# A change to a kernel

A Trainium2 kernel in Tile for eight cores. Each change is traced through the code before it is run; then its result is given, and at the end why.

## The inputs

From the reference program:

~~~python
kernel_name = 'mk_decoder_postln_d1_seqx_r8_d7e14a'
~~~

The reference program's inputs, by name, type and shape, before any split over the cores:

~~~text
x: bfloat16 [2, 512, 128]
ctx_1024: bfloat16 [2, 154, 128]
L0_attn_wq: bfloat16 [128, 128]
L0_attn_wk: bfloat16 [128, 128]
L0_attn_wv: bfloat16 [128, 128]
L0_attn_in_proj_w: bfloat16 [384, 128]
L0_attn_in_proj_b: bfloat16 [384]
L0_attn_out_w: bfloat16 [128, 128]
L0_attn_out_b: bfloat16 [128]
L0_xattn_Wq: bfloat16 [128, 128]
L0_xattn_bq: bfloat16 [128]
L0_xattn_Wk: bfloat16 [128, 128]
L0_xattn_bk: bfloat16 [128]
L0_xattn_Wv: bfloat16 [128, 128]
L0_xattn_bv: bfloat16 [128]
L0_xattn_Wo: bfloat16 [128, 128]
L0_xattn_bo: bfloat16 [128]
L0_ffn_wg: bfloat16 [8, 128]
L0_ffn_w1: bfloat16 [8, 256, 128]
L0_ffn_w3: bfloat16 [8, 256, 128]
L0_ffn_w2: bfloat16 [8, 128, 256]
~~~

## The kernel

This version passes the check below.

~~~python
import math
from contextlib import ExitStack
import numpy as np
import ml_dtypes
import concourse.bass as bass
import concourse.tile as tile
from concourse import mybir
from concourse.masks import make_identity
from concourse.kernels.custom_comms.mesh import tile_mesh_allgather_device
F32 = mybir.dt.float32
BF = mybir.dt.bfloat16
F16 = mybir.dt.float16
FR = mybir.dt.float32r
ACT = mybir.ActivationFunctionType
ALU = mybir.AluOpType
AX = mybir.AxisListType
S, D, H, HD, NK, E, I = 512, 128, 16, 8, 154, 8, 256
NR = NK - 128
C0 = 45.0
EARLY = 30.0
CX = 3.0
NEG = -1.0e30
ISQ8 = 1.0 / math.sqrt(8.0)
def input_shard_spec():
    return {"x": ("core_a", None, None), "ctx_1024": ("core_a", None, None)}
def _tables():
    th = (10000.0 ** (-2.0 * (np.arange(64) - 1.0) / 128)).astype(np.float32)
    ang = np.arange(S, dtype=np.float32)[None, :] * np.repeat(th, 2)[:, None]
    c = np.cos(ang).astype(np.float32)
    s = np.sin(ang).astype(np.float32)
    s[0::2] *= -1.0
    cs = np.concatenate([c[:, 0:128], s[:, 0:128], c[:, 128:], s[:, 128:]], 1)
    inv = (1.0 / 10000.0 ** (np.arange(0, 8, 2, dtype=np.float32) / 8)).astype(np.float32)
    def la(n):
        a = (10.0 * (np.arange(n, dtype=np.float32) / n))[:, None] * inv[None, :]
        a = a.astype(np.float32)
        co, si = np.cos(a), np.sin(a)
        ct = np.concatenate([co, co], 1).T
        st = np.concatenate([-si, si], 1).T
        return np.tile(ct, (16, 1)).astype(np.float32), np.tile(st, (16, 1)).astype(np.float32)
    cx, sx = la(S)
    ck, sk = la(NK)
    xk = np.concatenate([ck, sk], 1)
    own = np.zeros((4, 128, 640), np.float32)
    for r in range(4):
        own[r, :, 0:128] = c[:, r::4]
        own[r, :, 128:256] = s[:, r::4]
        own[r, :, 384:512] = cx[:, r::4] * ISQ8
        own[r, :, 512:640] = sx[:, r::4] * ISQ8
        k = np.arange(32)[:, None]
        p = np.arange(128)[None, :]
        m = np.where(p > 4 * k + r, NEG, 0.0)
        m0 = m.copy()
        m0[0] = np.where(p[0] > r, NEG, EARLY)
        mm = np.tile(np.concatenate([m0, m], 1), (4, 1)).astype(ml_dtypes.bfloat16)
        own[r, :, 256:384] = np.ascontiguousarray(mm).view(np.float32)
    cb = np.zeros((128, 388), np.float32)
    cb[:, 0:128] = np.eye(128)
    for h in range(4):
        cb[:, 128 + h] = (np.arange(128) // 8 % 4) == h
    cb[:, 132:260] = np.tile(np.eye(32), (4, 4))
    pm = np.arange(128).reshape(16, 2, 4)[:, ::-1].reshape(-1)
    cb[np.arange(128), 260 + pm] = 1.0
    return cs, own, xk, cb.astype(ml_dtypes.bfloat16)
def _selectors():
    t = np.zeros((128, 2, 171), np.float32)
    for l in range(2):
        for g in range(4):
            for c in range(9):
                t[32 * g + 9 * l + c, l, 27 + 36 * g + c] = 1.0
    return t.reshape(128, 342)
def _full_mask():
    t = 4 * np.arange(128)[None, :, None] + np.arange(4)[:, None, None]
    return np.where(np.arange(S)[None, None, :] > t, NEG, 0.0).astype(ml_dtypes.bfloat16)
def kernel(tc, ins, outs):
    nc = tc.nc
    out = outs[0]
    cs_np, own_np, xk_np, cb_np = _tables()
    cs_d = nc.inline_tensor(cs_np, name="cs_tab")
    own_d = nc.inline_tensor(own_np, name="own_tab")
    xk_d = nc.inline_tensor(xk_np, name="xk_tab")
    cb_d = nc.inline_tensor(cb_np, name="cb_tab")
    sl_d = nc.inline_tensor(_selectors(), name="sl_tab")
    mf_d = nc.inline_tensor(_full_mask(), name="mf_tab")
    groups = [list(range(8))]
    with tc.tile_pool(name="sb", bufs=1) as sb, \
         tc.tile_pool(name="ps", bufs=1, space=bass.MemoryType.PSUM) as ps, \
         ExitStack() as wide:
        banks = [wide.enter_context(tc.tile_pool(name="ps2", bufs=1, space=bass.MemoryType.PSUM)), 3]
        T = lambda shape, dt, name: sb.tile(shape, dt, name=name)
        def P(shape, dt, name, tag):
            if tag == "s":
                return banks[0].tile(shape, dt, name=name, tag=tag, bufs=banks[1])
            return ps.tile(shape, dt, name=name, tag=tag, bufs=1)
        EN = mybir.EngineType
        stack = ExitStack()
        stack.enter_context(tc.manual_schedule(engines={EN.PE, EN.Activation, EN.DVE, EN.Pool, EN.SP}))
        x = ins["x"][0]
        xT = T([128, 512], BF, "xT")
        wn = T([128, 3, 128], BF, "wn")
        win = T([128, 3, 128], BF, "win")
        cs0 = T([128, 2, 128], F32, "cs0")
        cs1 = T([128, 2, 384], F32, "cs1")
        own = T([128, 256], F32, "own")
        msk = T([128, 256], BF, "msk")
        idb_t = T([128, 128], BF, "idb_t")
        ownx = T([128, 256], F32, "ownx")
        cb = T([128, 388], BF, "cb")
        won = T([128, 128], BF, "won")
        wxn = T([128, 4, 128], BF, "wxn")
        bi = T([128, 3], BF, "bi")
        bx = T([128, 3], BF, "bx")
        ctx = T([128, 2, 128], BF, "ctx")
        xk = T([128, 2, NK], F32, "xk")
        rows = T([1, 2, 128], BF, "rows")
        wg = T([8, 128], BF, "wg")
        w1T = T([128, 2048], BF, "w1T")
        w3T = T([128, 2048], BF, "w3T")
        w2T = T([128, 2, 1024], BF, "w2T")
        warm = T([128, 512], BF, "warm")
        ctxT = T([128, 2, 128], BF, "ctxT")
        slt = T([128, 2, 171], FR, "slt")
        epsc = T([128, 1], F32, "epsc")
        xq = T([128, 128], BF, "xq")
        idr = T([128, 128], FR, "idr")
        c0 = T([128, 2], F32, "c0")
        onesr = T([1, 128], BF, "onesr")
        va = T([128, 4, 8, 32], FR, "va")
        pT = T([128, 4, 16, 128], FR, "pT")
        biF = T([128, 3], F32, "biF")
        sel = T([128, 4], F32, "sel")
        sel1 = T([128, 4], F32, "sel1")
        idf = T([128, 128], F32, "idf")
        idb = idb_t[:]
        itile = cb[:, 132:260]
        nc.vector.memset(warm[:], 0.0)
        nc.vector.memset(c0[:, 0:1], -C0)
        nc.vector.memset(epsc[:], 1e-5)
        rv = nc.vector.snap(nc.vector.partition_id() % 4)
        rg = nc.gpsimd.snap(nc.gpsimd.partition_id() % 4)
        nc.sync.dma_start(out=xT[:], in_=x, transpose=True)
        nc.sync.dma_start(out=cs0[:].rearrange("p a b -> p (a b)"), in_=cs_d[:, 0:256])
        nc.scalar.dma_start(out=wn[:, 1, :], in_=ins["L0_attn_wk"][:, :])
        nc.scalar.dma_start(out=wn[:, 0, :], in_=ins["L0_attn_wq"][:, :])
        nc.scalar.preload_act_table_set("natural_log_exp_and_others")
        nc.scalar.dma_start(out=win[:, 0:2, :], in_=ins["L0_attn_in_proj_w"][0:256, :].rearrange("(k p) d -> p k d", p=128))
        nc.scalar.dma_start(out=cb[:], in_=cb_d[:, :])
        nc.scalar.dma_start(out=cs1[:].rearrange("p a b -> p (a b)"), in_=cs_d[:, 256:1024])
        rs = nc.sync.snap(nc.sync.partition_id() % 4)
        nc.sync.dma_start(out=msk[:], in_=own_d[bass.ds(rs, 1), :, 256:384].rearrange("o p f -> (o p) f").bitcast(BF))
        nc.sync.dma_start(out=wn[:, 2, :], in_=ins["L0_attn_wv"][:, :])
        nc.sync.dma_start(out=win[:, 2, :], in_=ins["L0_attn_in_proj_w"][256:384, :])
        nc.vector.memset(c0[:, 1:2], -CX)
        nc.vector.memset(ctxT[:, 1, :], 0.0)
        nc.vector.memset(ctx[:, 1, :], 0.0)
        nc.gpsimd.dma_start(out=own[:], in_=own_d[bass.ds(rg, 1), :, 0:256].rearrange("o p f -> (o p) f"))
        make_identity(nc, idb)
        nc.gpsimd.dma_start(out=bi[:], in_=ins["L0_attn_in_proj_b"].rearrange("(k p) -> p k", p=128), allow_slow_non_contiguous=True)
        nc.gpsimd.memset(onesr[:], 1.0)
        nc.gpsimd.memset(va[:].rearrange("p a b c -> p (a b c)").bitcast(F32), 1.0)
        nc.gpsimd.tensor_scalar(out=sel[:], in0=cb[:, 128:132], scalar1=ISQ8, scalar2=None, op0=ALU.mult)
        nc.gpsimd.tensor_copy(biF[:], bi[:])
        def wload(k, n):
            nc.gpsimd.dma_start(out=wxn[:, k, :], in_=ins["L0_xattn_" + n][:, :])
        def bload(k, n):
            with nc.allow_non_contiguous_dma(reason="bias columns"):
                nc.gpsimd.dma_start(out=bx[:, k:k + 1], in_=ins["L0_xattn_" + n][:].unsqueeze(1))
        wload(1, "Wk")
        nc.gpsimd.dma_start(out=ctx[:, 0, :], in_=ins["ctx_1024"][0, 0:128, :])
        nc.gpsimd.dma_start(out=ctx[0:NR, 1, :], in_=ins["ctx_1024"][0, 128:NK, :])
        bload(1, "bk")
        bload(0, "bq")
        bload(2, "bv")
        nc.gpsimd.dma_start(out=xk[:].rearrange("p a b -> p (a b)"), in_=xk_d[:, :])
        nc.gpsimd.dma_start(out=won[:], in_=ins["L0_attn_out_w"][:, :])
        nc.gpsimd.dma_start(out=rows[:, 0, :], in_=ins["L0_attn_out_b"][:].unsqueeze(0))
        wload(0, "Wq")
        wload(2, "Wv")
        wload(3, "Wo")
        nc.gpsimd.dma_start(out=rows[:, 1, :], in_=ins["L0_xattn_bo"][:].unsqueeze(0))
        nc.gpsimd.dma_start(out=wg[:], in_=ins["L0_ffn_wg"][:, :])
        nc.gpsimd.tensor_copy(sel1[:], cb[:, 128:132])
        nc.gpsimd.tensor_copy(idf[:], idb)
        nc.gpsimd.tensor_copy(idr[:], idb)
        kxm = T([128, 4, 160], F16, "kxm")
        nc.gpsimd.memset(kxm[:, :, NK:160], 0.0)
        vx = T([128, 16, 9], F16, "vx")
        nc.gpsimd.memset(vx[:, :, 8:9], 1.0)
        vxr = T([128, 4, 4, 9], F16, "vxr")
        nc.gpsimd.memset(vxr[:], 0.0)
        for g in range(4):
            nc.gpsimd.memset(vxr[32 * g:32 * g + NR, :, g, 8:9], 1.0)
        pwm = P([128, 512], F32, "pwm", "o")
        def keepwarm(n, n2=256):
            for _ in range(n):
                nc.tensor.matmul(pwm[:, 0:n2], warm[:, 0:128], warm[:, 0:n2], start=True, stop=True)
        keepwarm(5, 512)
        wT = T([128, 2, 128], BF, "wT")
        pwk = P([128, 2, 1024], BF, "pwk", "s")
        pwq = P([128, 2, 512], F32, "pwq", "s")
        pwqb = pwq[:, 0, 0:64].bitcast(BF)
        nc.tensor.transpose(pwk[:, 0, 0:128], wn[:, 1, :], idb)
        nc.vector.tensor_copy(wT[:, 1, :], pwk[:, 0, 0:128])
        nc.tensor.transpose(pwqb, wn[:, 0, :], idb)
        nc.vector.tensor_copy(wT[:, 0, :], pwqb)
        keepwarm(1)
        nc.vector.tensor_copy(xq[:], xT[:].rearrange("p (i r) -> p r i", r=4)[:, bass.ds(rv, 1), :].rearrange("p o i -> p (o i)"))
        pu = P([128, 2, 512], F32, "pu_k", "s")
        nc.tensor.matmul(pu[:, 0, :], wT[:, 1, :], xT[:], start=True, stop=True)
        nc.tensor.matmul(pu[:, 1, 0:128], wT[:, 0, :], xq[:], start=True, stop=True)
        tk0 = T([128, 2, 128], F32, "tk0")
        tk1 = T([128, 2, 384], F32, "tk1")
        tq = T([128, 2, 128], F32, "tq")
        kT = T([128, 512], F32, "kT")
        wis = T([128, 2, 128], BF, "wis")
        wiq = T([128, 2, 128], F32, "wiq")
        wik = T([128, 2, 128], F32, "wik")
        wiv = T([128, 128], FR, "wiv")
        pwi = P([128, 4, 128], BF, "pwi", "m")
        nc.vector.tensor_copy(wis[:].rearrange("p k (i two) -> p (k i) two", two=2),
                              win[:, 0:2, :].rearrange("p k (i two) -> p (k i) two", two=2)[:, :, ::-1])
        keepwarm(1)
        for k, w in enumerate((win[:, 0, :], wis[:, 0, :], win[:, 1, :], wis[:, 1, :])):
            nc.tensor.transpose(pwi[:, k, :], w, idb)
        nc.scalar.copy(wiq[:], pwi[:, 0:2, :])
        nc.scalar.copy(wik[:], pwi[:, 2:4, :])
        for a in range(2):
            nc.vector.tensor_tensor(tq[:, a, :], pu[:, 1, 0:128], own[:, 128 * a:128 * a + 128], ALU.mult)
        for a in range(2):
            nc.vector.tensor_tensor(tk0[:, a, :], pu[:, 0, 0:128], cs0[:, a, :], ALU.mult)
        nc.vector.memset(ownx[:, 0:1], 0.0)
        nc.sync.dma_start(out=ownx[:], in_=own_d[bass.ds(rs, 1), :, 384:640].rearrange("o p f -> (o p) f"))
        nc.sync.dma_start(out=slt[:].rearrange("p a b -> p (a b)").bitcast(F32), in_=sl_d[:, :])
        nc.vector.memset(w1T[:, 0:1], 0.0)
        nc.sync.dma_start(out=w1T[:], in_=ins["L0_ffn_w1"].rearrange("e i h -> (e i) h"), transpose=True)
        nc.sync.dma_start(out=w3T[:], in_=ins["L0_ffn_w3"].rearrange("e i h -> (e i) h"), transpose=True)
        nc.sync.dma_start(out=w2T[:], in_=ins["L0_ffn_w2"].rearrange("e h i -> (e h) i"), transpose=True)
        keepwarm(2)
        pq = P([128, 128], F32, "pq", "o")
        for a in range(2):
            nc.tensor.matmul(pq[:], wiq[:, a, :], tq[:, a, :], start=(a == 0), stop=(a == 1))
        nc.tensor.transpose(pwk[:, 1, 0:128], wn[:, 2, :], idb)
        pk0 = pwq[:, 1, 0:128]
        for a in range(2):
            nc.tensor.matmul(pk0, wik[:, a, :], tk0[:, a, :], start=(a == 0), stop=(a == 1))
        qb = T([128, 4, 128], F32, "qb")
        nc.vector.scalar_tensor_tensor(out=qb[:], in0=pq[:].unsqueeze(1).to_broadcast([128, 4, 128]), scalar=biF[:, 0:1],
                                       in1=sel[:].unsqueeze(2).to_broadcast([128, 4, 128]), op0=ALU.add, op1=ALU.mult)
        wvT = T([128, 128], BF, "wvT")
        wvs = T([128, 128], BF, "wvs")
        nc.scalar.copy(wvT[:], pwk[:, 1, 0:128])
        nc.scalar.copy(wvs[:].rearrange("p (i two) -> p i two", two=2), pwk[:, 1, 0:128].rearrange("p (i two) -> p i two", two=2)[:, :, ::-1])
        nc.scalar.activation(kT[:, 0:128], pk0, ACT.Identity, bias=biF[:, 1:2], scale=1.0)
        for a in range(2):
            nc.vector.tensor_tensor(tk1[:, a, :], pu[:, 0, 128:512], cs1[:, a, :], ALU.mult)
        tv = T([128, 2, 512], F32, "tv")
        yv = T([128, 512], FR, "yv")
        puv = P([128, 512], F32, "puv", "m")
        nc.tensor.matmul(puv[:], wvT[:], xT[:], start=True, stop=True)
        pwv = P([128, 128], BF, "pwv", "o")
        nc.tensor.transpose(pwv[:], win[:, 2, :], idb)
        nc.scalar.copy(wiv[:], pwv[:])
        nc.vector.tensor_tensor(tv[:, 0, 0:128], puv[:, 0:128], cs0[:, 0, :], ALU.mult)
        nc.vector.tensor_tensor(tv[:, 0, 128:512], puv[:, 128:512], cs1[:, 0, :], ALU.mult)
        def scores(j, parts=(0, 1), pre=lambda pair: None, between=lambda: None):
            nq = 128 - 32 * j
            pair = {b: P([128, 2, 512], F32, f"st{j}{b}", "s") for b in parts}
            pre(pair)
            if j == 0:
                for _ in range(1):
                    nc.tensor.matmul(pair[0][:, 0, 0:256], warm[:, 0:128], warm[:, 0:256], start=True, stop=True, skip_group_check=True)
            for bs in (parts,):
                view = {2 * b + k: pair[b][:, k, 0:4 * nq].rearrange("p (h q) -> p h q", h=4) for b in bs for k in range(2)}
                for g, v in view.items():
                    nc.tensor.matmul(v, kT[32 * g:32 * g + 32, 128 * j:128 * j + 128],
                                     qb[32 * g:32 * g + 32, :, 32 * j:128], start=True, stop=False, skip_group_check=True)
                for g, v in view.items():
                    r0 = 32 * g
                    nc.tensor.matmul(v[:, :, 0:32],
                                     msk[r0:r0 + 32, (0 if j == 0 else 128):(128 if j == 0 else 256)],
                                     itile[r0:r0 + 32, :].rearrange("p (h q) -> p h q", h=4), start=False, stop=True, skip_group_check=True)
            for b in parts:
                if b == 1:
                    between()
                nc.scalar.activation(pT[:, j, 8 * b:8 * b + 8, 32 * j:128].rearrange("p (g h) q -> p g h q", g=2),
                                     pair[b][:, :, 0:4 * nq].rearrange("p g (h q) -> p g h q", h=4), ACT.Exp, bias=c0[:, 0:1], scale=1.0)
        def pvs(j, hfs=(0, 1)):
            for hf in hfs:
                for g in range(4):
                    nc.tensor.matmul(po[hf][32 * g:32 * g + 32, :, 32 * j:128], va[:, j, 2 * g + hf, :],
                                     pT[:, j, 4 * g + 2 * hf:4 * g + 2 * hf + 2, 32 * j:128],
                                     start=(j == 0), stop=(j == 3), skip_group_check=True)
        scores(0)
        pk1 = pu[:, 1, 128:256]
        pk2 = P([128, 256], F32, "pk2", "m")
        puvs = P([128, 512], F32, "puvs", "o")
        for a in range(2):
            nc.tensor.matmul(pk1, wik[:, a, :], tk1[:, a, 0:128], start=(a == 0), stop=(a == 1))
        nc.vector.tensor_scalar(out=kT[:, 128:256], in0=pk1, scalar1=biF[:, 1:2], scalar2=None, op0=ALU.add)
        nc.tensor.matmul(puvs[:], wvs[:], xT[:], start=True, stop=True)
        nc.vector.tensor_tensor(tv[:, 1, 0:128], puvs[:, 0:128], cs0[:, 1, :], ALU.mult)
        nc.vector.tensor_tensor(tv[:, 1, 128:512], puvs[:, 128:512], cs1[:, 1, :], ALU.mult)
        nc.vector.tensor_tensor(yv[:], tv[:, 0, :], tv[:, 1, :], ALU.subtract)
        nc.tensor.matmul(pk2[:], wik[:, 0, :], tk1[:, 0, 128:384], start=True, stop=False)
        scores(1)
        nc.tensor.matmul(pk2[:], wik[:, 1, :], tk1[:, 1, 128:384], start=False, stop=True)
        for a in range(2):
            nc.vector.tensor_scalar(out=kT[:, 256 + 128 * a:384 + 128 * a], in0=pk2[:, 128 * a:128 * a + 128], scalar1=biF[:, 1:2], scalar2=None, op0=ALU.add)
        pv = P([128, 4, 128], F32, "pv", "o")
        for j in range(4):
            nc.tensor.matmul(pv[:, j, :], yv[:, 128 * j:128 * j + 128], wiv[:], start=(j == 0), stop=(j == 3), skip_group_check=True)
        nc.vector.tensor_copy(va[:, :, :, 0:18].rearrange("p j b (l e) -> p (j b) l e", l=2)[:, :, :, 0:8],
                              pv[:].rearrange("p j (b l d) -> p (j b) l d", l=2, d=8))
        wkT = T([128, 2, 128], BF, "wkT")
        bxF = T([128, 5], F32, "bxF")
        k1 = T([128, 2, NK], F32, "k1")
        kx = T([128, NK], F32, "kx")
        ptc = []
        def ctx_transposes(pair):
            ptc.append(pair[1][:, 0, 256:448].bitcast(BF).rearrange("p (k n) -> p k n", k=3))
            nc.tensor.transpose(ptc[0][:, 1, :], ctx[:, 1, :], idb)
            nc.tensor.transpose(ptc[0][:, 2, :], wxn[:, 1, :], idb)
            nc.tensor.transpose(ptc[0][:, 0, :], ctx[:, 0, :], idb)
        def ctx_copies():
            nc.vector.tensor_copy(wkT[:, 0, :], ptc[0][:, 2, :])
            nc.vector.tensor_copy(wkT[:, 1, :].rearrange("p (h a b) -> p h a b", a=2, b=4),
                                  ptc[0][:, 2, :].rearrange("p (h a b) -> p h a b", a=2, b=4)[:, :, ::-1, :])
            nc.vector.tensor_copy(ctxT[:, 0, :], ptc[0][:, 0, :])
            nc.vector.tensor_copy(ctxT[:, 1, :].rearrange("p (g k) -> p g k", g=4)[:, :, 0:NR],
                                  ptc[0][:, 1, 0:NR].unsqueeze(1).to_broadcast([128, 4, NR]))
        scores(2, pre=ctx_transposes, between=ctx_copies)
        po = [P([128, 2, 128], F32, f"po{hf}", "om"[hf]) for hf in range(2)]
        pvs(0, (0,))
        scores(3)
        pvs(0, (1,))
        pvs(1)
        for f in range(2):
            pvs(2, (f,))
            pvs(3, (f,))
        oS = T([128, 4, 128], FR, "oS")
        for f in range(2):
            nc.scalar.copy(oS[:, 2 * f:2 * f + 2, :], po[f][:])
        wxT = T([128, 4, 128], BF, "wxT")
        wqs = T([128, 128], BF, "wqs")
        woF = T([128, 2, 128], FR, "woF")
        woT = T([128, 128], BF, "woT")
        wgF = T([128, 8], F32, "wgF")
        ppA = P([128, 2, 1024], BF, "ppA", "s")
        pwo = ppA[:, 0, 0:128]
        pwx = ppA[:, 1, 0:512].rearrange("p (k d) -> p k d", k=4)
        nc.tensor.transpose(pwo, won[:], idb)
        for k in (0, 2, 3):
            nc.tensor.transpose(pwx[:, k, :], wxn[:, k, :], idb)
        nc.tensor.transpose(ppA[:, 0, 384:392], wg[:], idb[0:8, 0:8])
        nc.scalar.copy(woT[:], pwo)
        nc.scalar.copy(woF[:, 0, :], pwo)
        nc.scalar.copy(wxT[:, 0, :], pwx[:, 0, :])
        nc.scalar.copy(wqs[:].rearrange("p (h a b) -> p h a b", a=2, b=4),
                       pwx[:, 0, :].rearrange("p (h a b) -> p h a b", a=2, b=4)[:, :, ::-1, :])
        def prep_c():
            nc.scalar.copy(wxT[:, 2:4, :], pwx[:, 2:4, :])
            nc.scalar.copy(wgF[:], ppA[:, 0, 384:392])
            nc.gpsimd.tensor_copy(woF[:, 1, :], wxT[:, 3, :])
        def prep_v():
            pvx = P([128, 2, 128], F32, "pvx", "m")
            for c in range(2):
                nc.tensor.matmul(pvx[:, c, :], ctxT[:, c, :], wxT[:, 2, :], start=(c == 0), stop=(c == 1), skip_group_check=True)
            nc.scalar.copy(vx[:, :, 0:8], pvx[:, 0, :].rearrange("p (h d) -> p h d", d=8))
            for g in range(4):
                nc.scalar.copy(vxr[32 * g:32 * g + NR, :, g, 0:8], pvx[32 * g:32 * g + NR, 1, 32 * g:32 * g + 32].rearrange("p (h d) -> p h d", d=8))
        def stats(z, name):
            st6 = T([128, 6], F32, "st6" + name)
            mv = T([128, 2], F32, "mv" + name)
            lv = T([128, 1], F32, "lv" + name)
            rs_ = T([128, 1], F32, "rs" + name)
            nc.vector.bn_stats(st6[:], z[:])
            nc.vector.bn_aggr(mv[:], st6[:])
            nc.scalar.activation(lv[:], mv[:, 1:2], ACT.Ln, bias=epsc[:], scale=1.0)
            nc.scalar.activation(rs_[:], lv[:], ACT.Exp, scale=-0.5)
            return mv, rs_
        def layernorm(z, name, odt, dst=None, between=lambda: None):
            mv, rs_ = stats(z, name)
            o = dst if dst is not None else T([128, 128], odt, "ln" + name)
            between()
            nc.vector.tensor_scalar(out=o[:], in0=z[:], scalar1=mv[:, 0:1], scalar2=rs_[:], op0=ALU.subtract, op1=ALU.mult)
            return o
        def normed(z, name):
            mv, rs_ = stats(z, name)
            xc = T([128, 128], FR, "xc" + name)
            dg = T([128, 128], FR, "dg" + name)
            nc.vector.tensor_scalar(out=xc[:], in0=z[:], scalar1=mv[:, 0:1], scalar2=None, op0=ALU.subtract)
            nc.vector.tensor_scalar(out=dg[:], in0=idf[:], scalar1=rs_[:], scalar2=None, op0=ALU.mult)
            return xc, dg, mv
        pwm = P([128, 512], F32, "pwm2", "o")
        pout = P([128, 16, 9], F32, "pout", "s")
        for f in range(2):
            for l in range(2):
                a = 27 - 18 * f - 9 * l
                nc.tensor.matmul(pout[:].rearrange("p h c -> p (h c)"), oS[:, 2 * f + l, :], slt[:, l, a:a + 144], start=(f == 0 and l == 0), stop=(f == 1 and l == 1))
        r1 = T([128, 16], F32, "r1")
        nc.vector.reciprocal(r1[:], pout[:, :, 8])
        o16 = T([128, 16, 8], FR, "o16")
        nc.vector.tensor_tensor(o16[:], pout[:, :, 0:8], r1[:].unsqueeze(2).to_broadcast([128, 16, 8]), ALU.mult)
        pz = P([128, 128], F32, "pz", "m")
        nc.tensor.matmul(pz[:], xq[:], idb, start=True, stop=False)
        nc.tensor.matmul(pz[:], onesr[:], rows[:, 0, :], start=False, stop=False)
        ppB = P([128, 512], F32, "ppB", "s")
        pkx = ppB[:, 0:320].rearrange("p (a n) -> p a n", a=2)
        for a in range(2):
            nc.tensor.matmul(pkx[:, a, :], wkT[:, a, :], ctxT[:].rearrange("p a b -> p (a b)")[:, 0:160], start=(a == 0), stop=False, skip_group_check=True)
        nc.tensor.matmul(ppB[:, 320:323], idb, bx[:], start=False, stop=False, skip_group_check=True)
        nc.tensor.matmul(ppB[:, 323:325], cb[:, 260:388], bx[:, 0:2], start=False, stop=True, skip_group_check=True)
        nc.vector.tensor_copy(bxF[:], ppB[:, 320:325])
        nc.vector.scalar_tensor_tensor(out=k1[:, 0, :], in0=pkx[:, 0, 0:NK], scalar=bxF[:, 1:1+1], in1=xk[:, 0, :], op0=ALU.add, op1=ALU.mult)
        keepwarm(2)
        pto1 = P([128, 128], FR, "pto1", "s")
        nc.tensor.transpose(pto1[:], o16[:].rearrange("p h d -> p (h d)"), idr[:])
        keepwarm(1)
        oT = T([128, 128], FR, "oT")
        nc.vector.tensor_copy(oT[:], pto1[:])
        nc.vector.scalar_tensor_tensor(out=k1[:, 1, :], in0=pkx[:, 1, 0:NK], scalar=bxF[:, 4:4+1], in1=xk[:, 1, :], op0=ALU.add, op1=ALU.mult)
        nc.vector.tensor_tensor(kx[:], k1[:, 0, :], k1[:, 1, :], ALU.add)
        nc.tensor.matmul(pz[:], bi[:, 2:3].to_broadcast([128, 128]), woT[:], start=False, stop=False)
        nc.tensor.matmul(pz[:], oT[:], woF[:, 0, :], start=False, stop=True)
        prep_c()
        for h in range(4):
            nc.gpsimd.tensor_scalar(out=kxm[:, h, 0:NK], in0=kx[:], scalar1=sel1[:, h:h + 1], scalar2=None, op0=ALU.mult)
        xc1, dg1, mv1 = normed(pz, "1")
        okm = T([128, 33], F32, "okm")
        gmin = T([1, 1], F32, "gmin")
        flag = T([1, 1], mybir.dt.int32, "flag")
        def in_range(r, n, lo, hi, nm, dst):
            ok = T([128, 2, n], F32, nm)
            hold = nc.gpsimd.tensor_scalar(out=ok[:, 0, :], in0=r, scalar1=lo, scalar2=None, op0=ALU.is_ge)
            nc.gpsimd.tensor_scalar(out=ok[:, 1, :], in0=r, scalar1=hi, scalar2=None, op0=ALU.is_le)
            nc.gpsimd.tensor_tensor(dst, ok[:, 0, :], ok[:, 1, :], ALU.mult)
            return hold
        in_range(r1[:], 16, 1e-36, 1e30, "okr", okm[:, 16:32])
        keepwarm(8)
        prep_v()
        keepwarm(2)
        pt1 = P([128, 128], F32, "pt1", "s")
        nc.tensor.matmul(pt1[:], xc1[:], dg1[:], start=True, stop=True)
        keepwarm(3)
        x1T = T([128, 128], F16, "x1T")
        nc.vector.tensor_copy(x1T[:], pt1[:])
        def cross_q(src, nm):
            pqx = P([128, 2, 128], F32, "pqx" + nm, "s")
            nc.tensor.matmul(pqx[:, 0, :], wxT[:, 0, :], src[:], start=True, stop=False, skip_group_check=True)
            nc.tensor.matmul(pqx[:, 1, :], wqs[:], src[:], start=False, stop=True, skip_group_check=True)
            q = T([128, 2, 128], F16, "qx" + nm)
            for a, b in ((0, 0), (1, 3)):
                nc.vector.scalar_tensor_tensor(out=q[:, a, :], in0=pqx[:, a, :], scalar=bxF[:, b:b + 1], in1=ownx[:, 128 * a:128 * a + 128], op0=ALU.add, op1=ALU.mult)
            return q
        qx = cross_q(x1T, "")
        keepwarm(3)
        px = T([128, 5, 4, 128], F16, "px")
        sx = [P([128, 2, 512], F32, f"sx{b}", "s") for b in range(3)]
        pox = sx[1][:, 1, 0:144].rearrange("p (h e) -> p h e", e=9)
        def xmain(g0, t):
            for a in range(2):
                for h in range(4):
                    for b in range(2):
                        r0 = 32 * (g0 + b)
                        nc.tensor.matmul(t[:, b, 128 * h:128 * h + 128], kxm[r0:r0 + 32, h, 0:128], qx[r0:r0 + 32, a, :], start=(a == 0 and h == 0), stop=(a == 1 and h == 3), skip_group_check=True)
        def xpv(g):
            for h in range(4):
                nc.tensor.matmul(pox[:, 4 * g + h, :], px[:, g, h, :], vx[:, 4 * g + h, :], start=(g == 0 and h == 0), stop=(g == 3 and h == 3), skip_group_check=True)
        def xexp(g0, ng, src):
            nc.scalar.activation(px[:, g0:g0 + ng, :, :].rearrange("p g h q -> p g (h q)"), src, ACT.Exp, bias=c0[:, 1:2], scale=1.0)
        xmain(0, sx[0])
        for a in range(2):
            for h in range(4):
                for gg in range(4):
                    nc.tensor.matmul(sx[1][32 * gg:32 * gg + 32, 0, 128 * h:128 * h + 128], kxm[32 * gg:32 * gg + 32, h, 128:160], qx[32 * gg:32 * gg + 32, a, :],
                                     start=(a == 0 and h == 0), stop=(a == 1 and h == 3), skip_group_check=True)
        keepwarm(1)
        xmain(2, sx[2])
        pz2 = P([128, 128], F32, "pz2", "m")
        nc.tensor.matmul(pz2[:], dg1[:], xc1[:], start=True, stop=False)
        nc.tensor.matmul(pz2[:], bx[:, 2:3].to_broadcast([128, 128]), wxT[:, 3, :], start=False, stop=False)
        nc.tensor.matmul(pz2[:], onesr[:], rows[:, 1, :], start=False, stop=False)
        xexp(0, 2, sx[0][:])
        xexp(4, 1, sx[1][:, 0:1, :])
        xexp(2, 2, sx[2][:])
        keepwarm(4)
        xpv(0)
        xpv(1)
        for h in range(4):
            nc.tensor.matmul(pox.rearrange("p (g h) e -> p h g e", g=4)[:, h, :, :], px[:, 4, h, :], vxr[:, h, :, :], start=False, stop=False, skip_group_check=True)
        xpv(2)
        xpv(3)
        keepwarm(4)
        rx = T([128, 16], F32, "rx")
        nc.vector.reciprocal(rx[:], pox[:, :, 8])
        ox = T([128, 16, 8], FR, "ox")
        nc.vector.tensor_tensor(ox[:], pox[:, :, 0:8], rx[:].unsqueeze(2).to_broadcast([128, 16, 8]), ALU.mult)
        pto = P([128, 128], FR, "pto", "s")
        nc.tensor.transpose(pto[:], ox[:].rearrange("p h d -> p (h d)"), idr[:])
        keepwarm(2)
        oxT = T([128, 128], FR, "oxT")
        nc.vector.tensor_copy(oxT[:], pto[:])
        nc.tensor.matmul(pz2[:], oxT[:], woF[:, 1, :], start=False, stop=True)
        keepwarm(9)
        xc2, dg2, _ = normed(pz2, "2")
        nc.scalar.preload_act_table(ACT.Silu)
        nc.gpsimd.tensor_scalar(out=okm[:, 32:33], in0=mv1[:, 1:2], scalar1=1e30, scalar2=None, op0=ALU.is_le)
        hold = in_range(rx[:], 16, 1.7e-5, 2e3, "okx", okm[:, 0:16])
        hold = hold.ins
        for n in (16, 8, 4):
            nc.gpsimd.tensor_tensor(okm[:, 0:n], okm[:, 0:n], okm[:, n:2 * n], ALU.mult)
        nc.gpsimd.tensor_tensor(okm[:, 0:4], okm[:, 0:4], okm[:, 32:33].to_broadcast([128, 4]), ALU.mult)
        nc.gpsimd.tensor_reduce(gmin[:], okm[:, 0:4], axis=AX.XYZWC, op=ALU.add)
        nc.gpsimd.tensor_scalar(out=flag[:], in0=gmin[:], scalar1=511.5, scalar2=None, op0=ALU.is_lt)
        def experts(transposed, direct, nm):
            pt2 = P([128, 128], F32, nm + "pt2", "m")
            transposed(pt2)
            x2Tb = T([128, 128], BF, nm + "x2Tb")
            nc.vector.tensor_copy(x2Tb[:], pt2[:])
            x2T = T([128, 128], F32, nm + "x2T")
            nc.vector.tensor_copy(x2T[:], pt2[:])
            ew = T([128, 8], F32, nm + "ew")
            ewa = T([128, 8], F32, nm + "ewa")
            ewb = T([128, 8], F32, nm + "ewb")
            m8 = T([128, 8], F32, nm + "m8")
            dd = T([128, 1], F32, nm + "dd")
            thh = T([128, 1], F32, nm + "thh")
            pl = P([128, 8], F32, nm + "pl", "m")
            hid, act = {}, {}
            def hidden(e0, k):
                h = P([128, 512], F32, f"{nm}hh{e0}{k}", "s")
                for c in range(4):
                    cc = 2 * e0 + c
                    nc.tensor.matmul(h[:, 128 * c:128 * c + 128], (w1T, w3T)[k][:, 128 * cc:128 * cc + 128], x2Tb[:], start=(c == 0), stop=(c == 3), skip_group_check=True)
                hid[e0, k] = h
            def silu(e0, c0_, n):
                sl = T([128, 128 * n], BF, f"{nm}sl{e0}{c0_}")
                nc.scalar.activation(sl[:], hid[e0, 0][:, 128 * c0_:128 * (c0_ + n)], ACT.Silu)
                return sl
            def gate(e0, c0_, n, sl):
                aa = T([128, 128 * n], BF, f"{nm}aa{e0}{c0_}")
                nc.vector.tensor_tensor(aa[:], hid[e0, 1][:, 128 * c0_:128 * (c0_ + n)], sl if n == 2 else sl[:], ALU.mult)
                return aa
            def down(e0, n, aa, tag):
                py = P([128, n, 128], F32, f"{nm}py{e0}", tag)
                for c in range(2 * n):
                    e = e0 + c // 2
                    nc.tensor.matmul(py[:, c // 2, :], aa[:, 128 * c:128 * c + 128], w2T[:, c % 2, 128 * e:128 * e + 128], start=(c == 0), stop=(c == 2 * n - 1), skip_group_check=True)
                return py
            def scaled(e, src, eng):
                se = T([128, 128], FR, f"{nm}se{e}")
                if eng is nc.scalar:
                    nc.scalar.mul(se[:], src, ew[:, e:e + 1])
                else:
                    nc.vector.tensor_scalar(out=se[:], in0=src, scalar1=ew[:, e:e + 1], scalar2=None, op0=ALU.mult)
                return se
            def add(se, last=False):
                nc.tensor.matmul(zacc[:], idr[:], se[:], start=False, stop=last)
            zacc = P([128, 128], F32, nm + "zacc", "o")
            hidden(0, 0)
            nc.tensor.matmul(pl[:], x2T[:], wgF[:], start=True, stop=True)
            hidden(2, 0)
            hidden(0, 1)
            hidden(4, 0)
            hidden(2, 1)
            nc.vector.max(m8[:], pl[:])
            nc.vector.tensor_tensor(dd[:], m8[:, 0:1], m8[:, 1:2], ALU.subtract)
            nc.vector.tensor_scalar(out=ewb[:], in0=pl[:], scalar1=m8[:, 1:2], scalar2=0.5, op0=ALU.is_ge, op1=ALU.mult)
            nc.vector.scalar_tensor_tensor(out=ewa[:], in0=pl[:], scalar=m8[:, 0:1], in1=ewb[:], op0=ALU.is_ge, op1=ALU.subtract)
            sl0 = silu(0, 0, 4)
            sl2 = silu(2, 0, 4)
            nc.scalar.activation(thh[:], dd[:], ACT.Tanh, scale=0.5)
            hidden(6, 0)
            hidden(4, 1)
            direct(zacc)
            sl4 = silu(4, 0, 4)
            sl6 = silu(6, 0, 4)
            aa0 = gate(0, 0, 4, sl0)
            nc.gpsimd.tensor_scalar(out=ewa[:], in0=ewa[:], scalar1=thh[:], scalar2=None, op0=ALU.mult)
            nc.gpsimd.tensor_tensor(ew[:], ewa[:], ewb[:], ALU.add)
            py0 = down(0, 2, aa0, "m")
            hidden(6, 1)
            aa2 = gate(2, 0, 4, sl2)
            aa4 = gate(4, 0, 4, sl4)
            s0 = [scaled(k, py0[:, k, :], nc.scalar) for k in range(2)]
            py2 = down(2, 2, aa2, "s")
            s2 = [scaled(2 + k, py2[:, k, :], nc.scalar) for k in range(2)]
            py4, py5 = [down(4 + k, 1, aa4[:, 256 * k:256 * k + 256], "s") for k in range(2)]
            s4 = [scaled(4, py4[:, 0, :], nc.scalar), scaled(5, py5[:, 0, :], nc.scalar)]
            if not nm:
                nc.scalar.preload_act_table_set("natural_log_exp_and_others")
            aa6 = gate(6, 0, 2, sl6[:, 0:256])
            aa7 = gate(6, 2, 2, sl6[:, 256:512])
            py6 = down(6, 1, aa6, "m")
            for se in s0:
                add(se)
            py7 = down(7, 1, aa7, "s")
            for se in s2 + s4:
                add(se)
            add(scaled(6, py6[:, 0, :], nc.vector))
            add(scaled(7, py7[:, 0, :], nc.vector), True)
            return zacc
        def transposed(t):
            nc.tensor.matmul(t[:], xc2[:], dg2[:], start=True, stop=True)
        def direct(t):
            nc.tensor.matmul(t[:], dg2[:], xc2[:], start=True, stop=False)
        wide.close()
        banks[:] = [wide.enter_context(tc.tile_pool(name="ps1", bufs=1, space=bass.MemoryType.PSUM)), 6]
        acc = experts(transposed, direct, "")
        mine = T([128, 128], BF, "mine")
        rflag = []
        layernorm(acc, "3", BF, mine, lambda: rflag.append(nc.values_load(flag[0:1, 0:1], min_val=0, max_val=1)))
        stack.close()
        tc.hold_ready_signals(groups, hold)
        every = T([128, 8, 128], BF, "every")
        def slow_path():
            mf = T([128, 512], BF, "mf")
            nc.sync.dma_start(out=mf[:], in_=mf_d[bass.ds(rs, 1), :, :].rearrange("o p f -> (o p) f"))
            o1 = T([128, 128], F32, "f_o1")
            nm = T([128, 1], F32, "f_nm")
            sm = T([128, 1], F32, "f_sm")
            rc = T([128, 1], F32, "f_rc")
            pe = T([128, 512], F32, "f_pe")
            pet = T([128, 4, 128], F32, "f_pet")
            def softmax(sc, n):
                nc.vector.tensor_reduce(nm[:], sc, axis=AX.X, op=ALU.max)
                nc.vector.tensor_scalar(out=nm[:], in0=nm[:], scalar1=-1.0, scalar2=None, op0=ALU.mult)
                nc.scalar.activation(pe[:, 0:n], sc, ACT.Exp, bias=nm[:], scale=1.0, accum_out=sm[:])
                nc.vector.reciprocal(rc[:], sm[:])
                nc.vector.tensor_scalar(out=pe[:, 0:n], in0=pe[:, 0:n], scalar1=rc[:], scalar2=None, op0=ALU.mult)
            for h in range(16):
                g, hh = h // 4, h % 4
                r0 = 32 * g
                sc = P([128, 512], F32, f"f_sc{h}", "s")
                nc.tensor.matmul(sc[:], qb[r0:r0 + 32, hh, :], kT[r0:r0 + 32, :], start=True, stop=False, skip_group_check=True)
                nc.tensor.matmul(sc[:], idb, mf[:], start=False, stop=True, skip_group_check=True)
                softmax(sc[:], 512)
                pt = P([128, 4, 128], F32, f"f_pt{h}", "s")
                for c in range(4):
                    nc.tensor.transpose(pt[:, c, :], pe[:, 128 * c:128 * c + 128], idf[:])
                nc.vector.tensor_copy(pet[:], pt[:])
                pov = P([128, 8], F32, f"f_po{h}", "m")
                for c in range(4):
                    nc.tensor.matmul(pov[:], pet[:, c, :], va[:, c, 2 * g + hh // 2, 9 * (hh % 2):9 * (hh % 2) + 8].bitcast(F32), start=(c == 0), stop=(c == 3))
                nc.vector.tensor_copy(o1[:, 8 * h:8 * h + 8], pov[:])
            def project(o, w, nm_, pre):
                pt = P([128, 128], F32, "f_t" + nm_, "s")
                nc.tensor.transpose(pt[:], o[:], idf[:])
                ot = T([128, 128], FR, "f_ot" + nm_)
                nc.vector.tensor_copy(ot[:], pt[:])
                z = P([128, 128], F32, "f_z" + nm_, "o")
                pre(z)
                nc.tensor.matmul(z[:], ot[:], w, start=False, stop=True)
                return layernorm(z, "f" + nm_, F32)
            def pre1(z):
                nc.tensor.matmul(z[:], bi[:, 2:3].to_broadcast([128, 128]), woT[:], start=True, stop=False)
                nc.tensor.matmul(z[:], onesr[:], rows[:, 0, :], start=False, stop=False)
                nc.tensor.matmul(z[:], xq[:], idb, start=False, stop=False)
            y1 = project(o1, woF[:, 0, :], "1", pre1)
            def pre2(z):
                nc.tensor.matmul(z[:], bx[:, 2:3].to_broadcast([128, 128]), wxT[:, 3, :], start=True, stop=False)
                nc.tensor.matmul(z[:], onesr[:], rows[:, 1, :], start=False, stop=False)
                nc.tensor.matmul(z[:], idf[:], y1[:], start=False, stop=False)
            pt1 = P([128, 128], F32, "f_pt1", "s")
            nc.tensor.transpose(pt1[:], y1[:], idf[:])
            y1T = T([128, 128], F16, "f_y1T")
            nc.vector.tensor_copy(y1T[:], pt1[:])
            fq = cross_q(y1T, "f")
            pvr = P([NR, 128], F32, "f_pvr", "m")
            nc.tensor.matmul(pvr[:], ctxT[:, 1, 0:NR], wxT[:, 2, :], start=True, stop=True)
            vr = T([NR, 128], F16, "f_vr")
            nc.vector.tensor_copy(vr[:], pvr[:])
            pex = T([128, 2, 128], F16, "f_pex")
            o2 = T([128, 128], F32, "f_o2")
            for h in range(16):
                g, hh = h // 4, h % 4
                r0 = 32 * g
                sc = P([128, NK], F32, f"f_sx{h}", "s")
                for a in range(2):
                    nc.tensor.matmul(sc[:], fq[r0:r0 + 32, a, :], kxm[r0:r0 + 32, hh, 0:NK], start=(a == 0), stop=(a == 1))
                softmax(sc[:], NK)
                pt = P([128, 2, 128], F32, f"f_px{h}", "s")
                nc.tensor.transpose(pt[:, 0, :], pe[:, 0:128], idf[:])
                nc.tensor.transpose(pt[0:NR, 1, :], pe[:, 128:NK], idf[:])
                nc.vector.tensor_copy(pex[:, 0, :], pt[:, 0, :])
                nc.vector.tensor_copy(pex[0:NR, 1, :], pt[0:NR, 1, :])
                pov = P([128, 8], F32, f"f_px_o{h}", "m")
                nc.tensor.matmul(pov[:], pex[:, 0, :], vx[:, h, 0:8], start=True, stop=False)
                nc.tensor.matmul(pov[:], pex[0:NR, 1, :], vr[:, 8 * h:8 * h + 8], start=False, stop=True)
                nc.vector.tensor_copy(o2[:, 8 * h:8 * h + 8], pov[:])
            y2 = project(o2, woF[:, 1, :], "2", pre2)
            layernorm(experts(lambda t: nc.tensor.transpose(t[:], y2[:], idf[:]),
                              lambda t: nc.tensor.matmul(t[:], idf[:], y2[:], start=True, stop=False), "f"), "f3", BF, mine)
        with tc.collective(replica_groups=groups, shared_outs=[every[:]], sems=1) as cc:
            (recv,) = cc.sems
            with tc.If(rflag[0] > 0, preferred_fallthrough_block=False):
                slow_path()
            cc.remote_dma_broadcast_einops(every[:], mine[:], remote_sem=recv, repeat="R p f -> S p R f")
            cc.wait_inc(recv, 16, acquire=[every[:]])
        nc.sync.dma_start(out=out.rearrange("b (i r) d -> i b r d", r=4), in_=every[:].rearrange("p (b r) d -> p b r d", b=2))
~~~

## The check

Each version is built for the chip and then run in the instruction-level simulator with its race detector on. The run must end, and the outputs must be finite and agree with the reference within bounds. A version can fail by a data race, a semaphore race, a deadlock, NaN or inf, wrong values, a read of memory that it has not written, or a refusal by the build. The simulator fills memory that was never written with NaN and refuses most reads of bytes that still belong to an earlier tile. Tile gives a tile its slot at its first write; tiles of one tag take their slots in the order in which the code first writes them, while other ready work may be reordered; a deadlock over slots is found when the kernel is built. The race detector takes semaphore waits and drains, with what follows from them, as order. Queue order serves between TensorE's matmuls and transposes, except in the row-tile case below; on another engine it does not order a compute instruction's write after an earlier compute instruction's read, whatever the distance. It also counts as data races, when nothing orders them, two engines on one PSUM bank and 32-partition quadrant, reads included; two matmuls from different row tiles of one tiling mode into one bank and quadrant; and two Pool instructions in which different Q7 cores both read or both write the same 16 partitions, the cores being counted from each operand's start partition. A wait on an engine's compute instruction covers its earlier compute instructions. Most reads of SBUF or PSUM bytes last written under another tensor's name are refused, padding included.

## Change 1, to the kernel above

~~~diff
--- before.py
+++ after.py
@@ -139,17 +139,17 @@
         rv = nc.vector.snap(nc.vector.partition_id() % 4)
         rg = nc.gpsimd.snap(nc.gpsimd.partition_id() % 4)
         nc.sync.dma_start(out=xT[:], in_=x, transpose=True)
+        nc.sync.dma_start(out=wn[:, 0, :], in_=ins["L0_attn_wq"][:, :])
         nc.sync.dma_start(out=cs0[:].rearrange("p a b -> p (a b)"), in_=cs_d[:, 0:256])
+        nc.sync.dma_start(out=wn[:, 2, :], in_=ins["L0_attn_wv"][:, :])
+        nc.sync.dma_start(out=win[:, 2, :], in_=ins["L0_attn_in_proj_w"][256:384, :])
+        nc.sync.dma_start(out=cs1[:].rearrange("p a b -> p (a b)"), in_=cs_d[:, 256:1024])
         nc.scalar.dma_start(out=wn[:, 1, :], in_=ins["L0_attn_wk"][:, :])
-        nc.scalar.dma_start(out=wn[:, 0, :], in_=ins["L0_attn_wq"][:, :])
+        nc.scalar.dma_start(out=win[:, 0:2, :], in_=ins["L0_attn_in_proj_w"][0:256, :].rearrange("(k p) d -> p k d", p=128))
         nc.scalar.preload_act_table_set("natural_log_exp_and_others")
-        nc.scalar.dma_start(out=win[:, 0:2, :], in_=ins["L0_attn_in_proj_w"][0:256, :].rearrange("(k p) d -> p k d", p=128))
         nc.scalar.dma_start(out=cb[:], in_=cb_d[:, :])
-        nc.scalar.dma_start(out=cs1[:].rearrange("p a b -> p (a b)"), in_=cs_d[:, 256:1024])
         rs = nc.sync.snap(nc.sync.partition_id() % 4)
         nc.sync.dma_start(out=msk[:], in_=own_d[bass.ds(rs, 1), :, 256:384].rearrange("o p f -> (o p) f").bitcast(BF))
-        nc.sync.dma_start(out=wn[:, 2, :], in_=ins["L0_attn_wv"][:, :])
-        nc.sync.dma_start(out=win[:, 2, :], in_=ins["L0_attn_in_proj_w"][256:384, :])
         nc.vector.memset(c0[:, 1:2], -CX)
         nc.vector.memset(ctxT[:, 1, :], 0.0)
         nc.vector.memset(ctx[:, 1, :], 0.0)
@@ -201,10 +201,13 @@
         pwqb = pwq[:, 0, 0:64].bitcast(BF)
         nc.tensor.transpose(pwk[:, 0, 0:128], wn[:, 1, :], idb)
         nc.vector.tensor_copy(wT[:, 1, :], pwk[:, 0, 0:128])
+        keepwarm(3)
         nc.tensor.transpose(pwqb, wn[:, 0, :], idb)
+        nc.vector.tensor_copy(xq[:], xT[:].rearrange("p (i r) -> p r i", r=4)[:, bass.ds(rv, 1), :].rearrange("p o i -> p (o i)"))
+        wis = T([128, 2, 128], BF, "wis")
+        nc.vector.tensor_copy(wis[:].rearrange("p k (i two) -> p (k i) two", two=2),
+                              win[:, 0:2, :].rearrange("p k (i two) -> p (k i) two", two=2)[:, :, ::-1])
         nc.vector.tensor_copy(wT[:, 0, :], pwqb)
-        keepwarm(1)
-        nc.vector.tensor_copy(xq[:], xT[:].rearrange("p (i r) -> p r i", r=4)[:, bass.ds(rv, 1), :].rearrange("p o i -> p (o i)"))
         pu = P([128, 2, 512], F32, "pu_k", "s")
         nc.tensor.matmul(pu[:, 0, :], wT[:, 1, :], xT[:], start=True, stop=True)
         nc.tensor.matmul(pu[:, 1, 0:128], wT[:, 0, :], xq[:], start=True, stop=True)
@@ -212,18 +215,18 @@
         tk1 = T([128, 2, 384], F32, "tk1")
         tq = T([128, 2, 128], F32, "tq")
         kT = T([128, 512], F32, "kT")
-        wis = T([128, 2, 128], BF, "wis")
         wiq = T([128, 2, 128], F32, "wiq")
         wik = T([128, 2, 128], F32, "wik")
         wiv = T([128, 128], FR, "wiv")
         pwi = P([128, 4, 128], BF, "pwi", "m")
-        nc.vector.tensor_copy(wis[:].rearrange("p k (i two) -> p (k i) two", two=2),
-                              win[:, 0:2, :].rearrange("p k (i two) -> p (k i) two", two=2)[:, :, ::-1])
-        keepwarm(1)
         for k, w in enumerate((win[:, 0, :], wis[:, 0, :], win[:, 1, :], wis[:, 1, :])):
             nc.tensor.transpose(pwi[:, k, :], w, idb)
         nc.scalar.copy(wiq[:], pwi[:, 0:2, :])
         nc.scalar.copy(wik[:], pwi[:, 2:4, :])
+        wvT = T([128, 128], BF, "wvT")
+        wvs = T([128, 128], BF, "wvs")
+        nc.scalar.copy(wvT[:], pwk[:, 1, 0:128])
+        nc.scalar.copy(wvs[:].rearrange("p (i two) -> p i two", two=2), pwk[:, 1, 0:128].rearrange("p (i two) -> p i two", two=2)[:, :, ::-1])
         for a in range(2):
             nc.vector.tensor_tensor(tq[:, a, :], pu[:, 1, 0:128], own[:, 128 * a:128 * a + 128], ALU.mult)
         for a in range(2):
@@ -235,21 +238,17 @@
         nc.sync.dma_start(out=w1T[:], in_=ins["L0_ffn_w1"].rearrange("e i h -> (e i) h"), transpose=True)
         nc.sync.dma_start(out=w3T[:], in_=ins["L0_ffn_w3"].rearrange("e i h -> (e i) h"), transpose=True)
         nc.sync.dma_start(out=w2T[:], in_=ins["L0_ffn_w2"].rearrange("e h i -> (e h) i"), transpose=True)
+        nc.tensor.transpose(pwk[:, 1, 0:128], wn[:, 2, :], idb)
         keepwarm(2)
         pq = P([128, 128], F32, "pq", "o")
         for a in range(2):
             nc.tensor.matmul(pq[:], wiq[:, a, :], tq[:, a, :], start=(a == 0), stop=(a == 1))
-        nc.tensor.transpose(pwk[:, 1, 0:128], wn[:, 2, :], idb)
         pk0 = pwq[:, 1, 0:128]
         for a in range(2):
             nc.tensor.matmul(pk0, wik[:, a, :], tk0[:, a, :], start=(a == 0), stop=(a == 1))
         qb = T([128, 4, 128], F32, "qb")
         nc.vector.scalar_tensor_tensor(out=qb[:], in0=pq[:].unsqueeze(1).to_broadcast([128, 4, 128]), scalar=biF[:, 0:1],
                                        in1=sel[:].unsqueeze(2).to_broadcast([128, 4, 128]), op0=ALU.add, op1=ALU.mult)
-        wvT = T([128, 128], BF, "wvT")
-        wvs = T([128, 128], BF, "wvs")
-        nc.scalar.copy(wvT[:], pwk[:, 1, 0:128])
-        nc.scalar.copy(wvs[:].rearrange("p (i two) -> p i two", two=2), pwk[:, 1, 0:128].rearrange("p (i two) -> p i two", two=2)[:, :, ::-1])
         nc.scalar.activation(kT[:, 0:128], pk0, ACT.Identity, bias=biF[:, 1:2], scale=1.0)
         for a in range(2):
             nc.vector.tensor_tensor(tk1[:, a, :], pu[:, 0, 128:512], cs1[:, a, :], ALU.mult)
~~~

### Trace

1. The diff, hunk by hunk.
 - Hunk 1: the loads of `wn[:, 0, :]` and `cs1` move from the Activation queue to SP. The `wn[:, 2, :]` and `win[:, 2, :]` loads move earlier on SP. The `win[:, 0:2, :]` load moves ahead of the table preload. Destinations and shapes are unchanged.
 - Hunk 2: `keepwarm(3)` enters before the `pwqb` transpose and `keepwarm(1)` leaves. The `xq` copy and the `wis` tile with its copy move before the `wT[:, 0, :]` copy.
 - Hunk 3: the old `wis` lines and another `keepwarm(1)` go. `wvT`, `wvs` and their two ScalarE copies from `pwk[:, 1, 0:128]` move up, right after the `wik` copy.
 - Hunk 4: the transpose of `wn[:, 2, :]` into `pwk[:, 1, 0:128]` moves up a few lines, before `keepwarm(2)`. The old `wvT`/`wvs` lines are deleted.

2. Hunk 1, queues. Does a later reader lose its data? The readers include `transpose(pwqb, wn[:, 0, :], idb)`, the `tk1` multiplies (`cs1`), the `wn[:, 2, :]` transpose and the `pwv` transpose. Each comes after its load in the text, so Tile records a read after write and waits on the load's semaphore. The Trainium skill says DMA order follows completion semaphores, not queue position, and Tile generates those. Each region is still written once. The transposing loads `xT`, `w1T`, `w3T`, `w2T` all stay on SP, so no second transposing stream appears. This hunk is sound.

3. Hunk 2, VectorE. The order becomes: `wT[:, 1, :]`, `xq`, `wis`, `wT[:, 0, :]`. `xq` reads `xT` (loaded) and `rv` (snapped). `wis` reads `win[:, 0:2, :]`, loaded on the Activation queue. None of these waits on TensorE work that itself waits on `wT[:, 0, :]`, so no cycle forms. The `pu` matmuls need `wT` and `xq`, all written before them.

4. `keepwarm(3)` writes `pwm[:, 0:256]` in tag "o" from `warm`, which was memset. The next "o" tile, `pq`, is first written after the last `pwm` matmul in text, so one slot suffices.

5. Hunk 3, the moved copies. The source is `pwk`, shape `[128, 2, 1024]` BF: 2 × 2048 bytes, two banks. Index 0 is the first bank, index 1 the second. Which instruction writes index 1 before `nc.scalar.copy(wvT[:], pwk[:, 1, 0:128])`?

6. All lines touching `pwk`, in the new text order:
 - `nc.tensor.transpose(pwk[:, 0, 0:128], wn[:, 1, :], idb)`: writes the first bank, columns 0 to 127.
 - `nc.vector.tensor_copy(wT[:, 1, :], pwk[:, 0, 0:128])`: reads the same bytes.
 - `nc.scalar.copy(wvT[:], pwk[:, 1, 0:128])`: reads the second bank.
 - the `wvs` copy: reads the same second-bank bytes through a pair swap.
 - `nc.tensor.transpose(pwk[:, 1, 0:128], wn[:, 2, :], idb)`: writes the second bank.
 The only writer of index 1 stands after both readers; between them are the `tq` and `tk0` multiplies, the `ownx` and `w1T` memsets, and the SP loads.

7. Could scheduling put the transpose first? Tile traces dependencies in program order, so copy then transpose is a write after read: the transpose waits for the copies. With PE and Activation under `manual_schedule`, nothing turns that edge around. The copies have no producer to wait for.

8. Could older bytes serve? `pwk` is the first tile of tag "s" in the wide pool, so no kernel instruction wrote that bank earlier. The first transpose fills 256 bytes of the first bank only. The bytes read are therefore never written, and the simulator holds NaN there.

9. Consequence: `wvT` and `wvs` feed `puv` and `puvs`, then `tv`, `yv`, `pv` and `va`, so the unwritten values would reach attention on every core. The transposed `Wv` lands in PSUM later and no instruction reads it.

10. Remaining places: `wiq` and `wik` still read `pwi` after its four transposes. `pk0` uses `pwq[:, 1, 0:128]`, written before `kT` reads it. Slots of "s" (`pwk`, `pwq`, `pu`) still release before `scores(0)` finishes; the moved transpose depends only on earlier copies, so no deadlock is seen.

11. Weighing: one fault, certain on every schedule, met early: ScalarE reads the second bank of `pwk` before any write. The forecast is a read of never-written PSUM, with NaN as its downstream form.

Verdict before the run: it reads memory that it has not written, or goes out of bounds (chance of passing: 3 in 100).

### Result

The version read memory that it had not written, or went out of bounds.

~~~text
concourse.bass_interp.WorkerFailure: Worker process crashed during simulation: 1 (exit code 1), 2 (exit code 1), 3 (exit code 1), 4 (exit code 1), 5 (exit code 1), 6 (exit code 1), 7 (exit code 1), 8 (exit code 1)
Worker 1 raised RuntimeError: Attempt to read data for psum tensor pwk_207 (id: 2) accessed memory that's uninitialized
(The other workers' errors are in this exception's `raised`, and on stderr.)
~~~

## Trying a fix

Steps 6 to 8 found this fault: the message's psum tensor `pwk_207` is `pwk`, whose second bank the `wvT` and `wvs` copies read unwritten. The `wn[:, 2, :]` transpose must precede both in the text; moving it there keeps the copies early.

~~~diff
--- before.py
+++ after.py
@@ -224,4 +224,5 @@
         nc.scalar.copy(wiq[:], pwi[:, 0:2, :])
         nc.scalar.copy(wik[:], pwi[:, 2:4, :])
+        nc.tensor.transpose(pwk[:, 1, 0:128], wn[:, 2, :], idb)
         wvT = T([128, 128], BF, "wvT")
         wvs = T([128, 128], BF, "wvs")
@@ -239,5 +240,4 @@
         nc.sync.dma_start(out=w3T[:], in_=ins["L0_ffn_w3"].rearrange("e i h -> (e i) h"), transpose=True)
         nc.sync.dma_start(out=w2T[:], in_=ins["L0_ffn_w2"].rearrange("e h i -> (e h) i"), transpose=True)
-        nc.tensor.transpose(pwk[:, 1, 0:128], wn[:, 2, :], idb)
         keepwarm(2)
         pq = P([128, 128], F32, "pq", "o")
~~~

The transpose now writes `pwk[:, 1, 0:128]` before either copy, so Tile records a read after write. TensorE order stays the same, since no TensorE instruction stood between the two places. The transpose needs only `wn[:, 2, :]` and `idb`, so no wait cycle forms, and `scores(0)` can still take the slot of `pwk` after the copies. No tile or byte is added. A hidden second fault in the moved loads is the small remaining risk. Chance of passing: 95 in 100.

The patched version was refused by the build.

~~~text
(Matmult: I-343)Source Kernel "test_kernel:timed_kernel"File "kernel.py",line 289 [INTERNAL_ERROR] [NCC_IXCG864] ISA check failed - Please open a support ticket at https:/issues/new. You may also be able to obtain more information using the 'XLA_IR_DEBUG' and 'XLA_HLO_DEBUG' environment variables.
~~~

### A second try, on top of the first

The first fault is gone, and the build now refuses a matmul that the first message hid. Counted from the hunk headers, `kernel.py` line 289 is the `nc.tensor.matmul(po[hf][32 * g:32 * g + 32, ...` of `pvs`; I-343 is an instruction name. The message gives no operand or field. Its operands `va` and `pT` are float32r, and for g from 1 to 3 its 32 output partitions start at 32, 64 or 96. The Trainium skill's PSUM page says that float32r matmuls force col_grp=0xf, all column groups, so a clash with such an output is a likely cause. It is not proven: the same line passed before the change, and no moved line touches it. A repair can supply a form without the forced mask; float32 views of both operands do, and leave the moved lines alone.

~~~diff
--- before.py
+++ after.py
@@ -287,6 +287,6 @@
             for hf in hfs:
                 for g in range(4):
-                    nc.tensor.matmul(po[hf][32 * g:32 * g + 32, :, 32 * j:128], va[:, j, 2 * g + hf, :],
-                                     pT[:, j, 4 * g + 2 * hf:4 * g + 2 * hf + 2, 32 * j:128],
+                    nc.tensor.matmul(po[hf][32 * g:32 * g + 32, :, 32 * j:128], va[:, j, 2 * g + hf, :].bitcast(F32),
+                                     pT[:, j, 4 * g + 2 * hf:4 * g + 2 * hf + 2, 32 * j:128].bitcast(F32),
                                      start=(j == 0), stop=(j == 3), skip_group_check=True)
         scores(0)
~~~

The float32 views name the same bytes, shapes and output, so slots, dependencies and values stay as they were, and the slow path already reads `va` as float32. If the refusal rests on float32r with an offset column tile, it goes. The large risk is that it rests on something else, such as a wait or an address that the new order altered, since the unchanged kernel passed with this line. The chance is therefore below even. Chance of passing: 40 in 100.

The patched version passed the check.

The run confirms both patches together; the patched version was not run on a chip. The unwritten read is cured. Try 2 guessed its cause: the kernel before the change passed with the same float32r operands and offsets, so the forced mask alone cannot explain the refusal. Its words "that the first message hid" are wrong too: change 1 got as far as the simulator, so the build had accepted that version and its message hid no such refusal. "slots, dependencies and values stay as they were" is unproven for values, since the matmuls now run as float32. The patch gives up float32r in `pvs`.

## Why change 1 failed

Tile takes dependencies from program order, so a read that stands before its writer in the text has no producer to wait for. Both parts rest on the code, and that a read of unwritten memory such as that of these ScalarE copies fails is the check's rule. Before the change the `wvT` and `wvs` copies stood after the transpose that fills their columns, and that order protected them.

The refusal's rule is not settled. The runs show that the build refuses the version with try 1 alone and accepts it once the operands of the `po` matmuls are viewed as float32. The line itself is not unlawful in every setting, because it stood unchanged in the kernel that passed. What in the changed order made the difference is not shown.

A chip would be harmed by the unwritten read too (not run): the Trainium skill says that PSUM data persists across executes, so `wvT` and `wvs` would take stale bytes, or zeros in the first kernel of a fresh process, and the V projection would be wrong.

The trace in hindsight. Step 6 decided it: listing the lines that touch `pwk` shows the sole writer of index 1 behind both readers. Steps 7 and 8 hold. The spread to attention in step 9 and the NaN form in step 11 were not reached, because the run stopped at the read itself. The verdict in step 11 names that read.

Step 10 is false about `pu`: `pk1 = pu[:, 1, 128:256]` is filled and read after `scores(0)` in the text, so `pu` keeps its slot past it. Its conclusion stands, since `scores(0)` needs two slots of "s" and those of `pwk` and `pwq` come free. The moved transpose also depends on the load of `wn[:, 2, :]` and on `idb`, not only on the copies.

The count in step 5 stands: 2 × 1024 BF elements are 4096 bytes, two banks. The patched version keeps the queue moves of step 2 and the early copies of step 5, and passes. It also got through the build, where a deadlock over slots is found, which bears out steps 3, 4 and 10. The refusal does not count against "one fault" in step 11: with the read mended by try 1, the build refused a matmul, which the trace did not foresee, but it had accepted change 1. Change 1 itself did not meet that refusal, since it got as far as the simulator; the refusal's cause is left open.

To carry over. When copies out of a PSUM tile are moved up, find the instructions that write the bytes of that slice and check that they still stand earlier in the text; a write to another index of the same tile does not count.
